# A change to a kernel

A Trainium2 kernel in raw Bass. Each change is traced through the code before it is run; then its result is given, and at the end why.

## The inputs

From the reference program:

~~~python
kernel_name = 'mk_conv_preact_d4_conv_nhwc768_r4_ed9d26'
~~~

The reference program's inputs, by name, type and shape:

~~~text
x: float32 [2, 48, 48, 192]
L0_conv_registers: float32 [16, 192]
L0_conv_qkv_w: float32 [576, 192]
L0_conv_qkv_b: float32 [576]
L0_conv_out_w: float32 [192, 192]
L0_conv_out_b: float32 [192]
L1_conv_in_proj_w: float32 [192, 192]
L1_conv_conv_w: float32 [96, 1, 3, 3]
L1_conv_conv_b: float32 [96]
L1_conv_x_proj_w: float32 [4, 44, 96]
L1_conv_dt_projs_w: float32 [4, 96, 12]
L1_conv_dt_projs_b: float32 [4, 96]
L1_conv_A_logs: float32 [384, 16]
L1_conv_Ds: float32 [384]
L1_conv_out_norm_g: float32 [96]
L1_conv_out_norm_b: float32 [96]
L1_conv_out_proj_w: float32 [192, 96]
L2_conv_in_proj_w: float32 [192, 192]
L2_conv_conv_w: float32 [96, 1, 3, 3]
L2_conv_conv_b: float32 [96]
L2_conv_x_proj_w: float32 [4, 44, 96]
L2_conv_dt_projs_w: float32 [4, 96, 12]
L2_conv_dt_projs_b: float32 [4, 96]
L2_conv_A_logs: float32 [384, 16]
L2_conv_Ds: float32 [384]
L2_conv_out_norm_g: float32 [96]
L2_conv_out_norm_b: float32 [96]
L2_conv_out_proj_w: float32 [192, 96]
L3_conv_qkv_w: float32 [192, 576]
L3_conv_qkv_b: float32 [576]
L3_conv_proj_w: float32 [192, 192]
L3_conv_proj_b: float32 [192]
L3_conv_rel_pos_h: float32 [31, 16]
L3_conv_rel_pos_w: float32 [31, 16]
~~~

## The kernel

This version passes the check below. Parts that the changes do not touch are left out, as marked.

~~~python
from contextlib import ExitStack
import numpy as np
import concourse.bass as bass
from concourse import mybir
F32 = mybir.dt.float32
F16 = mybir.dt.float16
BF16 = mybir.dt.bfloat16
ALU = mybir.AluOpType
ACT = mybir.ActivationFunctionType
AX_X = mybir.AxisListType.X
B, H, W, C = 2, 48, 48, 192
L = H * W
TOK = B * L
CP, CC = 96, 2
NH, HD = 12, 16
HPC = CP // HD
BH = B * NH
GROUPS = 32
GC = C // GROUPS
CH = 512
LCH = [(s, min(CH, L - s)) for s in range(0, L, CH)]
TCH = [(s, CH) for s in range(0, TOK, CH)]
NREG = 16
WIN = 7
PH, PW = 8, 16
NPH, NPW = H // PH, W // PW
NPT = NPH * NPW
KH, KW = PH + WIN - 1, PW + WIN - 1
CUTS = [(0, 5), (5, 5), (10, 4)]
# ... lines 30 to 35 left out
RK = 32
RW = NREL - 1
QROWS = 3 * HD + 2 * RW
KROWS = QROWS + 17
# ... lines 40 to 42 left out
    def __init__(self, eng, sem, base=0):
        self.eng, self.sem, self.base, self.n = eng, sem, base, 0
# ... lines 45 to 48 left out
class Scope:
# ... lines 50 to 58 left out
    def sb(self, name, shape, dtype=F32):
        return self.stack.enter_context(self.nc.sbuf_tensor(f"{self.name}_{name}", shape, dtype))
    def ps(self, name, shape, dtype=F32):
        return self.stack.enter_context(self.nc.psum_tensor(f"{self.name}_{name}", shape, dtype))
    def sem(self, name):
        self.sems.append(self.nc.alloc_semaphore(f"{self.name}_{name}"))
        return self.sems[-1]
    def block(self):
        return self.nc.Block()
def group_norm(nc, name, X, XN, group_mean, load=None):
    with Scope(nc, name) as s:
# ... lines 70 to 73 left out
        spread = s.sb("spread", [CP, CC * B])
# ... lines 75 to 79 left out
        loaded = s.sem("loaded")
        channel_ready, gm_ready, spread_ready, gv_ready = (
            s.sem(n) for n in ("channel", "gm", "spread", "gv"))
# ... lines 83 to 85 left out
        with s.block() as block:
            if load is not None:
                @block.sync
                def _(sp):
                    load(sp, loaded)
            @block.vector
            def _(dve):
# ... lines 93 to 108 left out
                dve.sem_inc(spread_ready, 1)
# ... lines 110 to 123 left out
            def _(pe):
                pe.wait_ge(channel_ready, 1)
                pe.matmul(gm_ps[:, 0:CC * B], group_mean[:, :], mv[:, :, 0], start=True, stop=True)\
                  .then_inc(gm_ready, 1)
                pe.wait_ge(spread_ready, 1)
                pe.matmul(gv_ps[:, 0:CC * B], group_mean[:, :], spread[:], start=True, stop=True)\
                  .then_inc(gv_ready, 1)
            @block.scalar
            def _(act):
                act.wait_ge(var_ready, 1)
                act.activation(sd[:], sd[:], ACT.Sqrt).then_inc(sd_ready, 1)
                act.wait_ge(affine_ready, 1)
                for n, (c, b) in enumerate(parts):
                    if n % 2 == 0:
                        act.activation(XN[:, c, b * L:(b + 1) * L], X[:, c, b * L:(b + 1) * L],
# ... lines 139 to 163 stand in the diff
                        mm = pe.matmul(acc[n % 4][:, 0:w], w_sb[:, k, m * CP:(m + 1) * CP],
                                       OT[:, k, at:at + w], start=k == 0, stop=k == chunks - 1)
                    mm.then_inc(ready, 1)
            @block.vector
            def _(dve):
                for n, (m, at, w) in enumerate(jobs):
                    dve.wait_ge(ready, n + 1)
                    x = X[:, m, at:at + w]
                    if bias_dram is not None:
                        dve.scalar_tensor_tensor(x, acc[n % 4][:, 0:w], b_sb[:, m:m + 1], x,
                                                 ALU.add, ALU.add).then_inc(added, 1)
                    else:
                        dve.tensor_tensor(x, acc[n % 4][:, 0:w], x, ALU.add).then_inc(added, 1)
                dve.wait_ge(added, len(jobs))
def qk_projection(nc, name, XN, wT, bias_dram, homes, regs=None, q_keep=None, early=(),
                  patches=False, copies=2):
    lch = [(at, PH * W) for at in range(0, L, PH * W)] if patches else LCH
    wide = L + (NREG if regs is not None else 0)
    with Scope(nc, name) as s:
# ... lines 183 to 189 left out
        loaded, ready, valued, rounded, split = (
            s.sem(n) for n in ("loaded", "ready", "valued", "rounded", "split"))
        stored = [s.sem(f"stored{i}") for i in range(2)]
        n_loads = 32 + (16 if regs is not None else 0)
        rows = [(q, c, b) for q in range(2) for c in range(CC) for b in range(B)]
        jobs = []
# ... lines 196 to 201 left out
        with s.block() as block:
            @block.sync
            def _(sp):
                sp.dma_start(w_sb[:], wT.rearrange("(k p) n -> p k n", p=CP)[:, :, 0:2 * C]).then_inc(loaded, 16)
                with nc.allow_non_contiguous_dma(reason="a bias column"):
                    sp.dma_start(b_sb[:], bias_dram[0:2 * C].rearrange("(c p) -> p c", p=CP))\
                      .then_inc(loaded, 16)
                if regs is not None:
                    sp.dma_start(r_sb[:], regs.rearrange("(k p) n -> p k n", p=CP)).then_inc(loaded, 16)
                for slot, (q, c, b) in enumerate(rows):
                    for load in early[slot::len(rows)]:
                        load(sp)
                    sp.wait_ge(split, per * (slot + 1))
                    for part, dst in homes(q, c, b):
                        sp.dma_start(dst, (hi, lo)[part][:, slot % 2, 0:wide]).then_inc(stored[slot % 2], 16)
                for x in stored:
                    sp.wait_ge(x, 16 * copies * len(rows) // 2)
            @block.tensor
            def _(pe):
                pe.wait_ge(loaded, n_loads)
                for n, (slot, q, c, b, at, w, is_reg) in enumerate(jobs):
                    if n >= 4:
                        pe.wait_ge(valued, n - 3)
                    for k in range(CC):
                        rhs = r_sb[:, k, :] if is_reg else XN[:, k, b * L + at:b * L + at + w]
                        mm = pe.matmul(acc[n % 4][:, 0:w], w_sb[:, k, q * C + c * CP:q * C + (c + 1) * CP],
                                       rhs, start=k == 0, stop=k == CC - 1)
                    mm.then_inc(ready, 1)
# ... lines 230 to 263 left out
            def _(act):
                for n, (slot, q, c, b, at, w, _) in enumerate(jobs):
                    act.wait_ge(valued, n + 1)
                    if slot >= 2:
                        act.wait_ge(stored[slot % 2], 16 * copies * (slot // 2))
                    act.activation(stored_order(n, hi[:, slot % 2, at:at + w]), home(n, value(n)), ACT.Copy)\
                       .then_inc(rounded, 1)
def v_projection(nc, name, XN, wT, bias_dram, V, regs=None):
    with Scope(nc, name) as s:
# ... lines 273 to 276 left out
        loaded, ready, done = s.sem("loaded"), s.sem("ready"), s.sem("done")
        n_loads = 32 + (16 if regs is not None else 0)
        jobs = [(n, 128) for n in range(TOK // 128)] + ([(TOK // 128, NREG)] if regs is not None else [])
        with s.block() as block:
            @block.sync
            def _(sp):
                sp.dma_start(w_sb[:], wT.rearrange("(k p) n -> p k n", p=CP)[:, :, 2 * C:3 * C]).then_inc(loaded, 16)
                sp.dma_start(bias[:], bias_dram[2 * C:3 * C].rearrange("(a n) -> a n", a=1).to_broadcast([128, C]))\
                  .then_inc(loaded, 16)
                if regs is not None:
                    sp.dma_start(r_sb[:], regs.rearrange("(k p) n -> p k n", p=CP)).then_inc(loaded, 16)
                sp.wait_ge(loaded, n_loads)
            @block.tensor
            def _(pe):
                pe.wait_ge(loaded, n_loads)
                for n, (tile, rows) in enumerate(jobs):
                    if n >= 4:
                        pe.wait_ge(done, n - 3)
                    for k in range(CC):
                        src = XN[:, k, tile * 128:(tile + 1) * 128] if rows == 128 else r_sb[:, k, :]
                        mm = pe.matmul(acc[n % 4][0:rows, 0:C], src, w_sb[:, k, :], start=k == 0, stop=k == CC - 1)
                    mm.then_inc(ready, 1)
            @block.vector
            def _(dve):
                dve.wait_ge(loaded, n_loads)
                for n, (tile, rows) in enumerate(jobs):
                    dve.wait_ge(ready, n + 1)
                    dve.tensor_tensor(V[0:rows, tile, :, 0:HD], acc[n % 4][0:rows, 0:C].rearrange("p (h d) -> p h d", d=HD),
                                      bias[0:rows, :].rearrange("p (h d) -> p h d", d=HD), ALU.add)\
                       .then_inc(done, 1)
                dve.wait_ge(done, len(jobs))
# ... lines 308 to 315 left out
def layer0_attention(nc, parts_dram, V, mask_d, eye_bf_d, eye, o_dram, sum_dram):
    HPB = 4
# ... lines 318 to 320 left out
    QP = NQ // 2
    WKR = WK + NREG
    PQ = PH * PW
    VO = HD + 1
    ROWS = [n * KW + (NREG if k == len(CUTS) - 1 else 0) for k, (_, n) in enumerate(CUTS)]
    LEAD = U
    JB = NH // HPB
    LOADS, STORES = 6 * 16, 8 * 16
    with Scope(nc, "l0a") as s:
# ... lines 330 to 335 left out
        P = s.sb("p", [PQ, 2, 2, WKR])
        PT = s.sb("pt", [128, 4, 2, len(CUTS), PQ])
        OS = [s.sb(f"os{i}", [128, QP, PQ]) for i in range(2)]
# ... lines 339 to 341 left out
        consts, ones_set, cleared = s.sem("consts"), s.sem("ones_set"), s.sem("cleared")
        loaded = [s.sem(f"loaded{i}") for i in range(HPB)]
        v_ready = [s.sem(f"v_ready{i}") for i in range(HPB)]
        stored = [s.sem(f"stored{i}") for i in range(2)]
# ... lines 346 to 348 left out
        def lead(eng, *sems):
            for x in sems:
                eng.sem_inc(x, LEAD)
# ... lines 352 to 357 left out
        with s.block() as block:
            @block.sync
            def _(sp):
                def load_pair(r, pair):
                    for e in (2 * pair, 2 * pair + 1):
                        row = r * (HPB * HD) + e * HD
# ... lines 364 to 389 left out
            def _(pool):
                for e in range(HPB):
                    pool.memset(VH[e][:, :, :, HD:VO], 1.0).then_inc(ones_set, 1)
                with pool.Fori(0, B) as b:
                    with pool.Fori(0, JB) as j:
                        i = pool.snap(b * JB + j)
                        for e in range(HPB):
                            pool.wait_ge(summed, i * NQ + (e // 2 + 1) * QP + LEAD - NQ)
                            for c, rows in enumerate(ROWS):
                                pool.wait_ge(ones_set, HPB)
                                pool.tensor_copy(VH[e][0:rows, :, c, 0:HD].unsqueeze(2),
                                                 V[0:rows, bass.ds(b * NPT, NPT), c, bass.ds(j * HPB + e, 1), :])\
                                    .then_inc(v_ready[e], 1)
# ... lines 403 to 501 left out
def ssm_conv(nc, name, XN, t, pre, U, UT, z_dram, eye):
# ... lines 503 to 505 left out
    with Scope(nc, name) as s:
# ... lines 507 to 517 left out
        loaded, padded, x_ready, placed, z_ready, z_moved, diag_made, taps_summed = (
            s.sem(n) for n in ("loaded", "padded", "x_ready", "placed", "z_ready", "z_moved", "diag_made",
                               "taps_summed"))
# ... lines 521 to 528 left out
        UNIT = 2 * PH
# ... lines 530 to 532 left out
        with s.block() as block:
            @block.sync
            def _(sp):
                sp.dma_start(w_sb[:], t[pre + "in_wT"].rearrange("(k p) n -> p k n", p=CP)).then_inc(loaded, 16)
                sp.dma_start(cw[:], t[pre + "conv_w"]).then_inc(loaded, 16)
                sp.dma_start(cb[:], t[pre + "conv_b"]).then_inc(loaded, 16)
                for n, (b, r) in enumerate(strips):
                    sp.wait_ge(z_moved, n + 1)
                    at = b * L + r * W
                    sp.dma_start(z_dram[:, at:at + STRIP], z[:, n % 2, :]).then_inc(z_stored[n % 2], 16)
                for x in z_stored:
                    sp.wait_ge(x, 16 * n_s // 2)
# ... lines 545 to 573 left out
            def _(pool):
                pool.memset(pad[:], 0.0).then_inc(padded, 1)
# ... lines 576 to 609 left out
            def _(dve):
# ... lines 611 to 615 left out
                for b, r in DVE_UNITS:
                    dve.wait_ge(placed, placed_for(b, r + UNIT))
                    c = image_of(conv[:, b, :])[:, r:r + UNIT, :]
                    for k in range(9):
                        src = pad[:, b, r + k // 3:r + k // 3 + UNIT, k % 3:k % 3 + W]
# ... lines 621 to 632 left out
def ssm_prepare(nc, name, t, pre, U, UT, dt_dram, du_dram, bc_dram, skip_dram):
    LEAD = 4
    with Scope(nc, name) as s:
# ... lines 636 to 648 left out
        loaded = s.sem("loaded")
# ... lines 650 to 657 left out
        stored = {k: s.sem(f"stored_{k}") for k in ("x0", "x1", *parts)}
        skipped, skip_stored, skip_own = s.sem("skipped"), s.sem("skip_stored"), s.sem("skip_own")
        STORES = {"x0": 2 * 16, "x1": 2 * 16, "t": 16, "u": 16}
        ROUNDS = {"x0": B * ND // 2, "x1": B * ND // 2, "t": B * ND, "u": B * ND}
        def lead(eng, *sems):
            for x in sems:
                eng.sem_inc(x, LEAD)
# ... lines 665 to 851 left out
        EYE = s.sb("eye", [DI, DI])
# ... lines 853 to 868 left out
        loaded = [s.sem(f"loaded{i}") for i in range(2)]
# ... lines 870 to 1065 left out
def ssm_gate(nc, name, t, pre, eye, ones_mean, y_dram, skip_dram, z_dram, YG):
# ... lines 1067 to 1069 left out
    with Scope(nc, name) as s:
# ... lines 1071 to 1082 left out
        loaded = [s.sem(f"loaded{b}") for b in range(B)]
# ... lines 1084 to 1089 left out
        jobs = [(b, r * W) for b in range(B) for r in range(0, H, PH)]
# ... lines 1091 to 1097 left out
            def _(sp):
                sp.dma_start(g[:], t[pre + "norm_g"]).then_inc(consts, 16)
                sp.dma_start(bb[:], t[pre + "norm_b"]).then_inc(consts, 16)
                for b in range(B):
                    sp.dma_start(z[:, b, :], z_dram[:, b * L:(b + 1) * L]).then_inc(z_loaded[b], 16)
                for b in range(B):
                    for dst, src in ((y, y_dram[2 * b + 1]), (yt, y_dram[2 * b + 2]), (sk, skip_dram[b])):
                        sp.dma_start(dst[:, b, :], src).then_inc(loaded[b], 16)
# ... lines 1106 to 1182 left out
def rel_terms(nc, name, QF, t, qx_dram, hx_dram):
    RG = 5
    LEAD = 16
    with Scope(nc, name) as s:
# ... lines 1187 to 1191 left out
        loaded, relative, cleared, ready, rounded, split = (
            s.sem(n) for n in ("loaded", "relative", "cleared", "ready", "rounded", "split"))
        stored = [s.sem(f"stored{i}") for i in range(2)]
        rows = [(grp, kind) for grp in range(2) for kind in range(2)]
        NR = len(rows)
        STORES = 16 * 2 * B
        NGR = RW // RG
        jobs = [(r, g) for r in range(NR) for g in range(NGR)]
        J = len(jobs)
        def lead(eng, *sems):
            for x in sems:
                eng.sem_inc(x, LEAD)
# ... lines 1204 to 1214 left out
        with s.block() as block:
            @block.sync
            def _(sp):
                sp.dma_start(table[:], t["l3_rel"][0]).then_inc(loaded, 16)
                sp.dma_start(last[:], t["l3_rel"][1]).then_inc(loaded, 16)
                for c in range(CC):
                    for r, (grp, kind) in enumerate(rows):
                        sp.wait_ge(split, c * J + (r + 1) * NGR + LEAD)
                        for b in range(B):
                            head = c * HPC + b * NH + 3 * grp
                            for part, buf in enumerate((hi, lo)):
                                if kind == 0:
                                    dst = hx_dram[head:head + 3, :, part, :]
                                    src = buf[0][:, b, :]
                                else:
                                    at = 3 * HD + part * RW
                                    dst = qx_dram[head:head + 3, at:at + RW, :]
                                    src = buf[1][3 * (RK - RW):3 * RK, b, :]
                                sp.dma_start(dst.rearrange("e k l -> k e l"), src).then_inc(stored[kind], 16)
                for x in stored:
                    sp.wait_ge(x, STORES * NR // 2 * CC + 1)
            @block.gpsimd
            def _(pool):
                for x in (hi, lo):
                    for b in range(B):
                        pool.memset(image(x[0], b)[:, RW:H, :], 0.0).then_inc(cleared, 1)
                        pool.memset(image(x[1], b)[:, :, RW:W], 0.0).then_inc(cleared, 1)
            @block.tensor
            def _(pe):
                pe.wait_ge(relative, 1)
                lead(pe, ready)
                for c in range(CC):
                    for n, (r, g) in enumerate(jobs):
                        grp, kind = rows[r]
                        q = QF[:, c, :].rearrange("p (b h w) -> p b h w", b=B, w=W)
                        pe.wait_ge(split, c * J + n - 3 + LEAD)
                        for x in range(RG):
                            at = g * RG + x
                            rhs = q[:, :, at, :] if kind == 0 else q[:, :, :, at]
                            lhs = table[:, kind, grp, RW - 1 - at:RW - 1 - at + RK, :].rearrange("p k e -> p (k e)")
                            mm = pe.matmul(acc[n % 4][:, x * B * H:(x + 1) * B * H], lhs, rhs, start=True, stop=True)
                        mm.then_inc(ready, 1)
            @block.scalar
            def _(act):
                lead(act, rounded)
                for x in stored:
                    act.sem_inc(x, 1)
                act.wait_ge(cleared, 4 * B)
                for c in range(CC):
                    for n, (r, g) in enumerate(jobs):
                        kind = rows[r][1]
                        act.wait_ge(ready, c * J + n + 1 + LEAD)
                        if g == 0:
                            act.wait_ge(stored[kind], c * (STORES * NR // 2) + r // 2 * STORES + 1)
                        act.activation(home(n, hi), banked(n), ACT.Copy).then_inc(rounded, 1)
            @block.vector
            def _(dve):
                lead(dve, split)
                dve.wait_ge(loaded, 32)
                dve.tensor_tensor(table[:], table[:], last[:], ALU.subtract).then_inc(relative, 1)
                dve.wait_ge(cleared, 4 * B)
                for c in range(CC):
# ... lines 1277 to 1283 stand in the diff
    KT = L // 128
    NQC = len(LCH)
    PAIRS = KT // 2
    SPH = NQC * PAIRS
    ST = HPB * SPH
    RG = 8 * W
    NRG = L // RG
# ... lines 1291 to 1302 stand in the diff
        VH = [s.sb(f"vh{i}", [128, KT, ONE]) for i in range(HPB)]
        P = s.sb("p", [128, NP, 2, CH])
        MX = s.sb("mx", [128, HPB, KT, NRG])
        M = s.sb("m", [128, KT])
# ... lines 1307 to 1312 stand in the diff
        o_ps = s.ps("o", [128, CH])
        consts, cleared = s.sem("consts"), s.sem("cleared")
# ... lines 1315 to 1321 stand in the diff
        units = []
        for e in range(HPB):
            for x in range(SPH):
                if x == FOLD_AT:
                    units.append(("fold", e - 1))
                units.append(("score", e * SPH + x))
        NU = len(units)
        unit_of = {u: n for n, u in enumerate(units)}
# ... lines 1330 to 1334 left out
        for e in range(HPB):
            for q, (qc, a, n) in enumerate(QUADS):
                last = e * SPH + qc * PAIRS + a + n - 1
# ... lines 1338 to 1353 left out
        def before_loop():
            for h in range(2):
                for slot in range(SPH if h == 0 else AHEAD):
                    for place in range(3):
                        for pos, what in mx_at.get((slot, place), []):
                            if (h, what[0]) != (0, "turn"):
                                yield h * NX + pos + (1 if h == 0 and pos < TURN_AT else 0), h, pos, what
        def variant(g):
            return max(g - (NRG - VAR), 0)
        def lead(eng, *sems):
            for x in sems:
                eng.sem_inc(x, START.get(x, LEAD))
        def load_head(sp, head, buf):
            sp.dma_start(K[buf][0:3 * HD, :], kx_dram[bass.ds(head, 1), :, :].rearrange("a r l -> (a r) l"))\
              .then_inc(loaded[buf], 16)
            for v in range(VAR):
                sp.dma_start(Q[buf][0:QROWS, v, :], qx_dram[bass.ds(head, 1), :, :].rearrange("a r l -> (a r) l"))\
                  .then_inc(loaded[buf], 16)
                sp.dma_start(Q[buf][QROWS:QROWS + 16, v, :],
                             hx_dram[bass.ds(head, 1), v * 8:(v + 1) * 8, :, :].rearrange("a r p l -> (a r p) l"))\
                  .then_inc(loaded[buf], 16)
        def load_shift(sp, buf):
# ... lines 1376 to 1388 stand in the diff
                for i in range(HPB):
                    sp.dma_start(K[i][3 * HD:KROWS, :], t["l3_places"]).then_inc(consts, 16)
                sp.dma_start(SEL[:], t["l3_sel"]).then_inc(consts, 16)
                for h in range(2):
                    load_head(sp, h, h)
                sp.wait_ge(mx_taken, NX + TURN_AT + 1 + LEAD)
                load_shift(sp, 0)
                with sp.Fori(0, NI) as i:
                    for e in range(HPB):
# ... lines 1398 to 1408 stand in the diff
                    sp.wait_ge(shift_loaded[b], SHIFTS * (NI + (1 if b < 1 else 0)))
            @block.gpsimd
            def _(pool):
                for i in range(HPB):
# ... lines 1413 to 1434 stand in the diff
                    out = mx_ps[bank]
                    if what[0] == "turn":
                        pe.transpose(out[0:KT, 0:128], M[:], eye[:, :]).then_inc(mx_made, 1)
                    else:
                        qt, g = divmod(what[1], NRG)
                        rows = KROWS - 1
                        pe.matmul(out[:, 0:RG], Q[h % HPB][0:rows, variant(g), qt * 128:(qt + 1) * 128],
                                  K[h % HPB][0:rows, g * RG:(g + 1) * RG], start=True, stop=True)\
                          .then_inc(mx_made, 1)
                def maxima(i, g, place):
                    for h, pos, what in stream(g, place):
                        if pos == 0:
                            pe.wait_ge(loaded[h % HPB], i * LOADS + (h // HPB + 1) * LOADS)
                        if what[0] == "turn":
                            pe.wait_ge(m_made, i * HPB + (h + LEAD))
                        mx_pass(i * (HPB * NX) + (h * NX + pos), h, (h + pos) % NR, what)
                def score(i, g, y):
                    e, x = divmod(g, SPH)
                    at, w = LCH[x // PAIRS]
                    n = unit_of["score", g]
                    if y == 0:
                        if x == 0:
                            pe.wait_ge(shift_loaded[e], i * SHIFTS + SHIFTS)
# ... lines 1458 to 1463 left out
                def values(i, e, q):
# ... lines 1465 to 1470 left out
                    if a == 0:
                        pe.wait_ge(o_taken, i * (HPB * NQC) + (e * NQC + qc + LEAD))
# ... lines 1473 to 1479 left out
                def fold(i, e, n):
                    pe.wait_ge(exped, i * NU + (n - 1 + LEAD))
                    pe.wait_ge(o_taken, i * (HPB * NQC) + ((e + 1) * NQC + LEAD))
# ... lines 1483 to 1489 left out
                pe.wait_ge(loaded[0], LOADS)
                pe.wait_ge(loaded[1], LOADS)
                for number, h, pos, what in before_loop():
                    if what[0] == "turn":
                        pe.wait_ge(m_made, h + LEAD)
# ... lines 1495 to 1512 left out
            def _(act):
                lead(act, exped, o_taken, out_stored)
                def take_o(i, e, qc):
                    at, w = LCH[qc]
                    act.wait_ge(summed, i * (HPB * NQD) + (e * NQD + (qc + 1) * (NQD // NQC) + LEAD))
                    act.activation(OS[:, at:at + w], o_ps[:, 0:w], ACT.Copy).then_inc(o_taken, 1)
                def take_out(i, e, n):
                    at, w = LCH[-1]
                    act.wait_ge(scored, i * NU + (n + 1 + LEAD))
                    act.wait_ge(out_stored, i * (HPB * STORES) + ((e + 1) * STORES + LEAD))
                    act.activation(OUT[:, 0, :], s_ps[n % 2][:, 0, :], ACT.Copy)
                    act.activation(OUT[0:32, 1, 0:w], s_ps[n % 2][0:32, 1, 0:w], ACT.Copy).then_inc(exped, 1)
                with act.Fori(0, NI) as i:
                    for g in range(ST):
                        e, x = divmod(g, SPH)
                        w = LCH[x // PAIRS][1]
                        if x == FOLD_AT:
# ... lines 1530 to 1532 left out
                        before = quad_of[g - NP] + 1 if g >= NP else quad_of[g - NP + ST] + 1 - HPB * NQD
                        act.wait_ge(summed, i * (HPB * NQD) + (before + LEAD))
                        act.activation(P[:, g % NP, :, 0:w], s_ps[n % 2][:, :, 0:w], ACT.Exp).then_inc(exped, 1)
                        for f, qc in ends_at.get(g, []):
                            take_o(i, f, qc)
                for g in range(2):
                    for f, qc in ends_at.get(g, []):
                        take_o(NI, f, qc)
# ... lines 1541 to 1547 stand in the diff
                        dve.tensor_scalar(M16[:], mx_ps[bank][0:KT, 0:128], -1.0, None, ALU.mult).then_inc(mx_taken, 1)
                    else:
                        qt, g = divmod(what[1], NRG)
                        dve.tensor_reduce(MX[:, h % HPB, qt, g:g + 1], mx_ps[bank][:, 0:RG], AX_X, ALU.max)\
                           .then_inc(mx_taken, 1)
                def join(number, h):
                    dve.wait_ge(mx_taken, number + LEAD)
                    dve.tensor_reduce(M[:], MX[:, h % HPB, :, :], AX_X, ALU.max).then_inc(m_made, 1)
                for number, h, pos, what in before_loop():
                    if h == 1 and pos == JOIN_AT:
                        join(NX, 0)
                    mx_take(number, h, number % NR, what)
                with dve.Fori(0, NI) as i:
                    for g in range(ST):
                        for place in range(3):
                            for h, pos, what in stream(g, place):
                                if pos == JOIN_AT:
                                    join(i * (HPB * NX) + h * NX, h - 1)
# ... lines 1566 to 1571 stand in the diff
        INV = s.sb("inv", [128, BH * L // 128])
        SPREAD = s.sb("spread", [CP, CC, TOK])
        RAW = s.sb("raw", [CP, CC, TOK]) if patches else OT
        sums_loaded, inverted, inv_stored, divided = (s.sem(n) for n in (
            "sums_loaded", "inverted", "inv_stored", "divided"))
        rows = [(c, b) for c in range(CC) for b in range(B)]
        loaded = [s.sem(f"loaded{i}") for i in range(len(rows))]
        spread = [s.sem(f"spread{i}") for i in range(len(rows))]
        flat = lambda d: d[:, :].rearrange("a l -> (a l)").rearrange("(p n) -> p n", p=128)
        with s.block() as block:
            @block.sync
            def _(sp):
                sp.dma_start(SUMS[:], flat(sum_dram)).then_inc(sums_loaded, 16)
                for r, (c, b) in enumerate(rows):
                    for part, src in o_rows(c, b):
                        sp.dma_start(RAW[part, c, b * L:(b + 1) * L], src).then_inc(loaded[r], 16)
                sp.wait_ge(inverted, 1)
                sp.dma_start(flat(inv_dram), INV[:]).then_inc(inv_stored, 16)
                sp.wait_ge(inv_stored, 16)
                for r, (c, b) in enumerate(rows):
                    for h in range(HPC):
                        head = b * NH + c * HPC + h
                        sp.dma_start(SPREAD[h * HD:(h + 1) * HD, c, b * L:(b + 1) * L],
                                     inv_dram[head:head + 1, :].to_broadcast([HD, L])).then_inc(spread[r], 16)
            @block.vector
            def _(dve):
                dve.wait_ge(sums_loaded, 16)
                dve.reciprocal(INV[:], SUMS[:]).then_inc(inverted, 1)
                for r, (c, b) in enumerate(rows):
                    dve.wait_ge(loaded[r], 16 * len(o_rows(c, b)))
                    dve.wait_ge(spread[r], 16 * HPC)
                    strips = NPH if patches else 1
                    for g in range(strips):
                        tokens = slice(b * L + g * (L // strips), b * L + (g + 1) * (L // strips))
                        home, raw, inv = OT[:, c, tokens], RAW[:, c, tokens], SPREAD[:, c, tokens]
                        if patches:
                            home = home.rearrange("p (h x w) -> p x h w", x=NPW, w=PW)
                            raw, inv = (m.rearrange("p (x h w) -> p x h w", x=NPW, w=PW) for m in (raw, inv))
                        dve.tensor_tensor(home, raw, inv, ALU.mult).then_inc(divided, 1)
                dve.wait_ge(divided, len(rows) * (NPH if patches else 1))
def build(nc, t, out):
    with ExitStack() as outer:
        g = Scope(nc, "g")
        outer.enter_context(g)
        X = g.sb("x", [CP, CC, TOK])
        group_mean = g.sb("group_mean", [CP, CP])
        eye = g.sb("eye", [128, 128])
        ones_mean = g.sb("ones_mean", [DI, DI])
        def dram(name, shape, dtype):
            return nc.dram_tensor(name, shape, dtype, kind="Internal").ap()
        def load(sp, sem):
# ... lines 1623 to 1627 left out
            sp.dma_start(eye[:], t["eye"]).then_inc(sem, 16)
            sp.dma_start(ones_mean[:], t["ones_mean"]).then_inc(sem, 16)
        load.total = 16 * (CC * B + 3)
        with Scope(nc, "l0") as s0:
            parts = [[dram(f"l0_{w}{p}", [B * C, LK], F16) for p in range(2)] for w in "qk"]
            v_dram = dram("l0_values", [TOK + 128, C], F32)
            o_dram = dram("l0_out", [B * C, L], F32)
            sum_dram = dram("l0_sums", [BH, L], F32)
            inv_dram = dram("l0_inverses", [BH, L], F32)
            V = s0.sb("v", [110, B * NPT, len(CUTS), NH, HD])
            v_stored, v_loaded = s0.sem("v_stored"), s0.sem("v_loaded")
            def patch_loads():
                def transfer(dst, src):
                    return lambda sp: sp.dma_start(dst.rearrange("p h e -> p (h e)"), src).then_inc(v_loaded, 16)
                loads = []
                reg_at = CUTS[-1][1] * KW
                for b in range(B):
                    for p in range(NPT):
                        _, (kr, kc), _ = window_of(p)
                        for c, (r0, nr) in enumerate(CUTS):
                            src = v_dram[b * L:(b + 1) * L, :].rearrange("(h w) e -> h w e", w=W)
# ... lines 1649 to 1653 left out
            with Scope(nc, "l0n") as sn:
                XN = sn.sb("xn", [CP, CC, TOK])
# ... lines 1656 to 1661 left out
                        def _(sp):
                            half = TOK // 256
                            for k in range(2):
                                sp.dma_start(
                                    v_dram[0:TOK, :].rearrange("(n p) e -> p n e", p=128)[:, k * half:(k + 1) * half, :],
                                    VT[:, k * half:(k + 1) * half, :, :].rearrange("p n h e -> p n (h e)"))\
                                  .then_inc(v_stored, 16)
                            sp.dma_start(v_dram[TOK:TOK + NREG, :],
                                         VT[0:NREG, TOK // 128, :, :].rearrange("p h e -> p (h e)")).then_inc(v_stored, 16)
                            sp.wait_ge(v_stored, 48)
# ... lines 1672 to 1678 left out
                def _(sp):
                    sp.wait_ge(v_loaded, 16 * B * NPT * (len(CUTS) + 1))
            layer0_attention(nc, parts, V, t["l0_mask"], t["eye_bf"], eye, o_dram, sum_dram)
        with Scope(nc, "l0o") as so:
            OT = so.sb("ot", [CP, CC, TOK])
            load_output(nc, "l0t", lambda c, b: [(slice(0, CP), o_dram[b * C + c * CP:b * C + (c + 1) * CP, :])],
                        sum_dram, inv_dram, OT, patches=True)
            out_projection(nc, "l0p", X, OT, t["l0_owT"], t["L0_conv_out_b"], CP, CC)
        for layer in (1, 2):
# ... lines 1688 to 1691 left out
            du_dram = dram(pre + "dup", [B * ND, 3, DI, L], BF16)
            bc_dram = dram(pre + "bcp", [B * ND * 2, NS, L], F32)
            y_dram = dram(pre + "y", [B * 2 + 1, DI, L], F32)
            with Scope(nc, pre + "u") as su:
                U = su.sb("u", [DI, B, L])
                UT = su.sb("ut", [DI, B, L])
                with Scope(nc, pre + "n") as sn:
                    XN = sn.sb("xn", [CP, CC, TOK])
                    group_norm(nc, f"gn{layer}", X, XN, group_mean)
                    ssm_conv(nc, pre + "conv", XN, t, pre, U, UT, z_dram, eye)
                ssm_prepare(nc, pre + "prep", t, pre, U, UT, dt_dram, du_dram, bc_dram, skip_dram)
            ssm_scan(nc, pre + "scan", t, pre, dt_dram, du_dram, bc_dram, y_dram)
            with Scope(nc, pre + "o") as so:
                YG = so.sb("yg", [DI, 1, TOK])
                ssm_gate(nc, pre + "gate", t, pre, eye, ones_mean, y_dram, skip_dram, z_dram, YG)
                out_projection(nc, pre + "proj", X, YG, t[pre + "owT"], None, DI, 1)
        qx_dram = dram("l3_qx", [BH, QROWS, L], F16)
        kx_dram = dram("l3_kx", [BH, 3 * HD, L], F16)
# ... lines 1710 to 1716 stand in the diff
            return [(part, x[heads, j * HD:(j + 1) * HD, :]) for j, part in enumerate(order)]
        with Scope(nc, "l3") as s3:
            V = s3.sb("v", [128, TOK // 128, NH, HD])
            with Scope(nc, "l3q") as sq:
                QF = sq.sb("qf", [CP, CC, TOK])
                with Scope(nc, "l3n") as sn:
                    XN = sn.sb("xn", [CP, CC, TOK])
                    group_norm(nc, "gn3", X, XN, group_mean)
# ... lines 1725 to 1745 stand in the diff
    p = np.arange(CP)
    k["group_mean"] = (p[:, None] // GC == p[None, :] // GC).astype(np.float32) / GC
    k["ones_mean"] = np.full((DI, DI), 1.0 / DI, np.float32)
    ch = np.arange(DI)[:, None, None] % 32
    k["pick"] = (ch == 8 * np.arange(4)[None, :, None] + np.arange(128)[None, None] // NS).astype(bf16)
    col = np.arange(32)[None, None]
    k["state_sum"] = (col == 8 * np.arange(4)[None, :, None] + np.arange(128)[:, None, None] // NS).astype(np.float32)
    places = np.zeros((KROWS - 3 * HD, L), np.float16)
    key, row, col = np.arange(L), np.arange(L) // W, np.arange(L) % W
    for part in range(2):
        on = col >= FAR
        places[part * RW + col[on] - FAR, key[on]] = 1
        on = row >= H - RK
        places[2 * RW + 2 * (row[on] % 8) + part, key[on]] = 1
# ... lines 1760 to 1796 left out
        for head in range(HPC):
# ... lines 1798 to 1827 left out
~~~

## The check

Each version is built for the chip and then run in the instruction-level simulator with its race detector on. The run must end, and the outputs must be finite and agree with the reference within bounds. A version can fail by a data race, a semaphore race, a deadlock, NaN or inf, wrong values, a read of memory that it has not written, or a refusal by the build. The simulator fills memory that was never written with NaN and refuses most reads of bytes that still belong to an earlier tile.

## Change 1, to the kernel above

~~~diff
--- before.py
+++ after.py
@@ -139,25 +139,37 @@
                                        ACT.Identity, scale=rstd[:, n:n + 1], bias=shift[:, n:n + 1])\
                            .then_inc(xn_act, 1)
                 act.wait_ge(xn_act, 2)
-def out_projection(nc, name, X, OT, wT, bias_dram, rows, chunks):
+def out_projection(nc, name, X, OT, wT, bias_dram, rows, chunks, o_rows=None, out=None):
     with Scope(nc, name) as s:
         w_sb = s.sb("w", [rows, chunks, C])
         b_sb = s.sb("b", [CP, CC])
         acc = [s.ps(f"acc{i}", [CP, CH]) for i in range(4)]
-        loaded, ready, added = s.sem("loaded"), s.sem("ready"), s.sem("added")
-        jobs = [(m, at, w) for m in range(CC) for at, w in TCH]
+        loaded, ready, added, stored = (s.sem(n) for n in ("loaded", "ready", "added", "stored"))
+        o_loaded = [s.sem(f"o_loaded{b}") for b in range(B)]
+        jobs = [(m, at, w) for at, w in TCH for m in range(CC)]
         with s.block() as block:
             @block.sync
             def _(sp):
+                if o_rows is not None:
+                    for b in range(B):
+                        for c in range(chunks):
+                            sp.dma_start(OT[:, c, b * L:(b + 1) * L], o_rows(c, b)).then_inc(o_loaded[b], 16)
                 sp.dma_start(w_sb[:], wT.rearrange("(k p) n -> p k n", p=rows)).then_inc(loaded, 16)
                 if bias_dram is not None:
                     with nc.allow_non_contiguous_dma(reason="a bias column"):
                         sp.dma_start(b_sb[:], bias_dram.rearrange("(c p) -> p c", p=CP)).then_inc(loaded, 16)
                 sp.wait_ge(loaded, 32 if bias_dram is not None else 16)
+                if out is not None:
+                    for n, (m, at, w) in enumerate(jobs):
+                        sp.wait_ge(added, n + 1)
+                        sp.dma_start(out[m * CP:(m + 1) * CP, at:at + w], X[:, m, at:at + w]).then_inc(stored, 16)
+                    sp.wait_ge(stored, 16 * len(jobs))
             @block.tensor
             def _(pe):
                 pe.wait_ge(loaded, 32 if bias_dram is not None else 16)
                 for n, (m, at, w) in enumerate(jobs):
+                    if o_rows is not None:
+                        pe.wait_ge(o_loaded[(at + w - 1) // L], 16 * chunks)
                     if n >= 4:
                         pe.wait_ge(added, n - 3)
                     for k in range(chunks):
@@ -1277,7 +1289,7 @@
                     for n, (r, g) in enumerate(jobs):
                         dve.wait_ge(rounded, c * J + n + 1 + LEAD)
                         dve.tensor_tensor(home(n, lo), banked(n), home(n, hi), ALU.subtract).then_inc(split, 1)
-def layer3_attention(nc, t, qx_dram, kx_dram, hx_dram, V, eye, o_dram, sum_dram):
+def layer3_attention(nc, t, qx_dram, kx_dram, hx_dram, V, eye, o_dram, sum_dram, inv_dram):
     LEAD = 160
     HPB = 3
     NI = BH // HPB
@@ -1291,12 +1303,12 @@
     VAR = RK // 8
     NMX = KT * NRG
     NR = 3
-    AHEAD, FOLD_AT, JOIN_AT, TURN_AT = 8, 6, 2, 6
+    AHEAD, FOLD_AT, JOIN_AT, TURN_AT, INVERT_AT = 8, 6, 2, 6, 20
     QUADS = [(qc, a, min(2, PAIRS - a)) for qc in range(NQC) for a in range(0, PAIRS, 2)]
     NQD = len(QUADS)
     ONE = 2 * HD
     NP = 5
-    LOADS, SHIFTS, STORES = 16 * (2 * VAR + 1), 16 * VAR, 16 * 2 * NQC
+    LOADS, SHIFTS, STORES = 16 * (2 * VAR + 1), 16 * VAR, 16 * NQC
     with Scope(nc, "l3a") as s:
         Q = [s.sb(f"q{i}", [KROWS, VAR, L], F16) for i in range(HPB)]
         K = [s.sb(f"k{i}", [KROWS, L], F16) for i in range(HPB)]
@@ -1307,6 +1319,10 @@
         M16 = s.sb("m16", [KT, 128], F16)
         OS = s.sb("os", [128, L])
         OUT = s.sb("out", [128, 2, CH])
+        SUMS = s.sb("sums", [128, KT])
+        INV = s.sb("inv", [128, KT])
+        SPREAD = s.sb("spread", [128, 2, CH])
+        NORM = s.sb("norm", [128, 2, CH])
         SEL = s.sb("sel", [128, 32])
         s_ps = [s.ps(f"s{i}", [128, 2, CH]) for i in range(2)]
         mx_ps = [s.ps(f"mx{i}", [128, CH]) for i in range(NR)]
@@ -1315,7 +1331,9 @@
         loaded = [s.sem(f"loaded{i}") for i in range(HPB)]
         v_ready = [s.sem(f"v_ready{i}") for i in range(HPB)]
         shift_loaded = [s.sem(f"shift_loaded{i}") for i in range(HPB)]
-        out_stored = s.sem("out_stored")
+        sums_stored, sums_loaded, inverted, inv_stored, inv_spread, divided, out_stored = (
+            s.sem(n) for n in ("sums_stored", "sums_loaded", "inverted", "inv_stored", "inv_spread", "divided",
+                               "out_stored"))
         scored, exped, summed, o_taken, mx_made, mx_taken, m_made = (
             s.sem(n) for n in ("scored", "exped", "summed", "o_taken", "mx_made", "mx_taken", "m_made"))
         START = {summed: LEAD - 2, o_taken: LEAD - 1, mx_made: LEAD + 1, mx_taken: LEAD + 1}
@@ -1376,13 +1394,27 @@
             for v in range(VAR):
                 sp.dma_start(Q[buf][KROWS - 1:KROWS, v, :].rearrange("a (t q) -> a t q", q=128), M16[:, :])\
                   .then_inc(shift_loaded[buf], 16)
-        def store_out(sp, row):
+        def pieces(tile):
             for j in range(NQC):
                 at, w = LCH[j]
-                src = OUT[32 * (j % 4):32 * (j % 4) + 32, j // 4, 0:w]
+                yield at, w, tile[32 * (j % 4):32 * (j % 4) + 32, j // 4, 0:w]
+        def store_out(sp, row, count):
+            for at, w, src in pieces(OUT):
+                sp.dma_start(sum_dram[bass.ds(row, 1), at:at + w], src[HD:HD + 1, :]).then_inc(sums_stored, 16)
+            sp.wait_ge(sums_stored, count * STORES + LEAD)
+            sp.dma_start(SUMS[:], sum_dram[bass.ds(row, 1), :].rearrange("a (p n) -> (a p) n", p=128))\
+              .then_inc(sums_loaded, 16)
+            sp.wait_ge(inverted, count + LEAD)
+            sp.dma_start(inv_dram[bass.ds(row, 1), :].rearrange("a (p n) -> (a p) n", p=128), INV[:])\
+              .then_inc(inv_stored, 16)
+            sp.wait_ge(inv_stored, count * 16 + LEAD)
+            for at, w, dst in pieces(SPREAD):
+                sp.dma_start(dst[0:HD, :], inv_dram[bass.ds(row, 1), at:at + w].to_broadcast([HD, w]))\
+                  .then_inc(inv_spread, 16)
+            sp.wait_ge(divided, count + LEAD)
+            for at, w, src in pieces(NORM):
                 sp.dma_start(o_dram[bass.ds(row, 1), :, at:at + w].rearrange("a d l -> (a d) l"), src[0:HD, :])\
                   .then_inc(out_stored, 16)
-                sp.dma_start(sum_dram[bass.ds(row, 1), at:at + w], src[HD:HD + 1, :]).then_inc(out_stored, 16)
         with s.block() as block:
             @block.sync
             def _(sp):
@@ -1398,11 +1430,11 @@
                         sp.wait_ge(scored, i * NU + (score_unit(e * SPH - 1) + 1 + LEAD))
                         load_head(sp, (i * HPB + e + 2) % BH, (e + 2) % HPB)
                         sp.wait_ge(exped, i * NU + (unit_of["fold", e - 1] + 1 + LEAD))
-                        store_out(sp, i * HPB + e)
+                        store_out(sp, i * HPB + e, i * HPB + (e + 1))
                         sp.wait_ge(mx_taken, i * (HPB * NX) + ((e + 2) * NX + TURN_AT + 1 + LEAD))
                         load_shift(sp, (e + 1) % HPB)
                 sp.wait_ge(exped, NI * NU + 1 + LEAD)
-                store_out(sp, BH)
+                store_out(sp, BH, BH + 1)
                 sp.wait_ge(out_stored, STORES * (BH + 1) + LEAD)
                 for b in range(HPB):
                     sp.wait_ge(loaded[b], LOADS * (NI + (1 if b < 2 else 0)))
@@ -1413,22 +1445,31 @@
                     pool.memset(VH[i][:], 0.0).then_inc(cleared, 1)
                 pool.memset(P[:], 0.0).then_inc(cleared, 1)
                 pool.memset(OS[:], 0.0).then_inc(cleared, 1)
-                pool.wait_ge(cleared, HPB + 2)
+                pool.memset(SPREAD[:], 0.0).then_inc(cleared, 1)
+                pool.wait_ge(cleared, HPB + 3)
                 for i in range(HPB):
                     pool.memset(VH[i][:, :, HD:ONE], 1.0).then_inc(cleared, 1)
+                for x in (sums_stored, sums_loaded, inv_stored, inv_spread, divided):
+                    pool.sem_inc(x, LEAD)
+                def divide(count):
+                    pool.wait_ge(inv_spread, count * STORES + LEAD)
+                    pool.wait_ge(out_stored, count * STORES - STORES + LEAD)
+                    pool.tensor_tensor(NORM[:], OUT[:], SPREAD[:], ALU.mult).then_inc(divided, 1)
                 with pool.Fori(0, B) as b:
                     with pool.Fori(0, NH // HPB) as j:
                         i = pool.snap(b * (NH // HPB) + j)
                         for e in range(HPB):
-                            pool.wait_ge(cleared, 2 * HPB + 2)
+                            divide(i * HPB + (e + 1))
+                            pool.wait_ge(cleared, 2 * HPB + 3)
                             pool.wait_ge(summed, i * (HPB * NQD) + ((e + 1 - HPB) * NQD + LEAD))
                             pool.tensor_copy(VH[e][:, :, 0:HD].unsqueeze(2),
                                              V[:, bass.ds(b * KT, KT), bass.ds(j * HPB + e, 1), :])\
                                 .then_inc(v_ready[e], 1)
+                divide(BH + 1)
             @block.tensor
             def _(pe):
                 pe.wait_ge(consts, 16 * (HPB + 1))
-                pe.wait_ge(cleared, 2 * HPB + 2)
+                pe.wait_ge(cleared, 2 * HPB + 3)
                 lead(pe, scored, summed, mx_made)
                 def mx_pass(number, h, bank, what):
                     pe.wait_ge(mx_taken, number + (LEAD + 1 - NR))
@@ -1541,7 +1582,11 @@
                 take_out(NI, -1, 0)
             @block.vector
             def _(dve):
-                lead(dve, m_made, mx_taken)
+                lead(dve, m_made, mx_taken, inverted)
+                def invert(count):
+                    dve.wait_ge(sums_loaded, count * 16 + LEAD)
+                    dve.wait_ge(inv_stored, count * 16 - 16 + LEAD)
+                    dve.reciprocal(INV[:], SUMS[:]).then_inc(inverted, 1)
                 def mx_take(number, h, bank, what):
                     dve.wait_ge(mx_made, number + (LEAD + 1))
                     if what[0] == "turn":
@@ -1566,6 +1611,9 @@
                                 if what[0] == "turn":
                                     dve.wait_ge(shift_loaded[(h - 2) % HPB], i * SHIFTS + ((h - 2) // HPB + 1) * SHIFTS)
                                 mx_take(i * (HPB * NX) + (h * NX + pos), h, (h + pos) % NR, what)
+                        if g % SPH == INVERT_AT:
+                            invert(i * HPB + (g // SPH + 1))
+                invert(BH + 1)
 def load_output(nc, name, o_rows, sum_dram, inv_dram, OT, patches=False):
     with Scope(nc, name) as s:
         SUMS = s.sb("sums", [128, BH * L // 128])
@@ -1710,7 +1758,7 @@
         hx_dram = dram("l3_hx", [BH, RK, 2, L], F16)
         ox_dram = dram("l3_out", [BH + 1, HD, L], F32)
         sum_dram = dram("l3_sums", [BH + 1, L], F32)
-        inv_dram = dram("l3_inverses", [BH, L], F32)
+        inv_dram = dram("l3_inverses", [BH + 1, L], F32)
         def l3_homes(q, c, b):
             heads = slice(b * NH + c * HPC, b * NH + (c + 1) * HPC)
             x, order = ((qx_dram, (0, 0, 1)), (kx_dram, (0, 1, 0)))[q]
@@ -1725,21 +1773,13 @@
                     v_projection(nc, "l3v", XN, t["l3_wT"], t["l3_b"], V)
                     qk_projection(nc, "l3qk", XN, t["l3_wT"], t["l3_b"], l3_homes, q_keep=QF, copies=3)
                 rel_terms(nc, "l3r", QF, t, qx_dram, hx_dram)
-            layer3_attention(nc, t, qx_dram, kx_dram, hx_dram, V, eye, ox_dram, sum_dram)
+            layer3_attention(nc, t, qx_dram, kx_dram, hx_dram, V, eye, ox_dram, sum_dram, inv_dram)
         with Scope(nc, "l3o") as so:
             OT = so.sb("ot", [CP, CC, TOK])
             def l3_rows(c, b):
                 head = b * NH + c * HPC + 1
-                return [(slice(0, CP), ox_dram[head:head + HPC, :, :].rearrange("h d l -> (h d) l"))]
-            load_output(nc, "l3l", l3_rows, sum_dram[1:BH + 1, :], inv_dram, OT)
-            out_projection(nc, "l3p", X, OT, t["l3_pwT"], t["l3_pb"], CP, CC)
-        stored = g.sem("stored")
-        with nc.Block() as block:
-            @block.sync
-            def _(sp):
-                for c in range(CC):
-                    sp.dma_start(out[c * CP:(c + 1) * CP, :], X[:, c, :]).then_inc(stored, 16)
-                sp.wait_ge(stored, 16 * CC)
+                return ox_dram[head:head + HPC, :, :].rearrange("h d l -> (h d) l")
+            out_projection(nc, "l3p", X, OT, t["l3_pwT"], t["l3_pb"], CP, CC, l3_rows, out)
 def shape_constants():
     bf16 = mybir.dt.np(BF16)
     k = {}
~~~

### Trace

1. The diff, in order.
- `out_projection` gains `o_rows` and `out`, semaphores `stored` and `o_loaded[b]`, a chunk-major job order, loads of `OT` and stores of `X`.
- `layer3_attention` gains `inv_dram`, `INVERT_AT = 20`, `STORES = 16 * NQC`, and buffers `SUMS`, `INV`, `SPREAD`, `NORM`.
- Six semaphores join `out_stored`.
- `store_out` becomes a chain: sums out, sums in, inverse out, inverse spread, normalised rows out. It now takes a `count`.
- The Pool program gains a memset of `SPREAD` (so the `cleared` totals rise by one), leads on five semaphores, and `divide(count)` ahead of each `VH[e]` copy and after the loop.
- The Vector program gains `invert(count)` at `g % SPH == 20` and once after the loop.
- `build` grows `inv_dram` to `BH + 1` rows, drops `load_output` for layer 3 and drops the final store block.

2. `out_projection`. With `TCH` holding 9 chunks and `CC = 2`, there are 18 jobs. Job 0 is (0, 0, 512) and waits `o_loaded[0] >= 32`: two DMAs of 16 for b = 0. Chunk 4 covers 2048..2559, so `(at + w - 1) // L` = 2559 // 2304 = 1, and it waits only `o_loaded[1]`. The b = 0 half was already waited by PE at job 0, so both halves are ordered. The last chunk gives 4607 // 2304 = 1. The layer 1 and 2 calls pass no `o_rows`, so those waits fall away.

3. Does the store of `X` read finished data? Job n's add carries `.then_inc(added, 1)`, Sync waits `added >= n + 1`, and adds come from one engine in job order. `stored >= 288` closes the tail that the removed block held. `o_rows` now returns one AP, and `OT` is loaded from `ox_dram`, which attention's `sp.wait_ge(out_stored, STORES * (BH + 1) + LEAD)` completes. This place closes.

4. Space. In bytes per partition: Q 55296, K 13824, VH 6912, P 20480, MX 1296, M/M16/SEL 456, OS 9216, OUT 4096, new 72 + 72 + 4096 + 4096 = 8336, X 36864, V 27648, and small constants near 1.3 KB. That is about 185.7 KB in decimal units, against about 208 KiB usable by the Trainium skill's SBUF page. It fits.

5. New operands. `NORM = OUT * SPREAD` runs on Pool with all three in SBUF, legal. `SPREAD` is zeroed whole, then rows 0..15 of each 32-row piece are overwritten by DMA. `SUMS[128, 18]` holds 2304 values, which matches one `sum_dram` row. `take_out` fills only `OUT[0:32, 1, 0:w]`, with w = 256, while `divide` reads all of `OUT[:, 1, :]`. Partitions 32..127 of half 1 and columns 256..511 have no writer among the printed lines. Hidden lines may initialise `OUT`, so this stays an open question of unwritten bytes. Whether it is ever reached depends on the order of the loop.

6. Counts. `pieces` yields 5, so `sums_stored`, `inv_spread` and `out_stored` each gain 80 per head, equal to `STORES`. `sums_loaded` and `inv_stored` gain 16. The first `divide(1)` waits `inv_spread >= 80 + 160` and `out_stored >= 160`. The leads come from Pool for five, Scalar for `out_stored`, Vector for `inverted`. The values agree.

7. What must happen before `divide(1)` returns? On Sync, trip i = 0, e = 0, `store_out(sp, 0, 1)` stands behind `sp.wait_ge(exped, ... unit_of["fold", e - 1] + 1 + LEAD)`. Units are score 0..5 and then ("fold", -1), since `FOLD_AT = 6`; the fold is unit 6 and the wait is `exped >= 167`. Scalar must finish exps 0..5 and `take_out` for the fold.

8. What does exp 5 need? `NP = 5`, so for g = 5 `before = quad_of[0] + 1` = 1, and Scalar waits `summed >= 161`. `summed` starts at LEAD - 2 = 158. Two quads carried from the notional previous trip raise it to 160; the third increment is quad 0 of head 0. `QUADS` has 25 entries and quad 0 covers score slots 0 and 1, so the reuse wait is on head 0's own first value matmuls.

9. Do those matmuls need Pool? They multiply P by `VH[0]`. Its values are written only by `pool.tensor_copy(VH[e][:, :, 0:HD]...)`, whose signal is `v_ready[e]`; the memsets before it leave zeros and ones. The body of `values` is partly left out, so the exact `v_ready` wait is not visible. `v_ready` has no printed waiter elsewhere, and this operand is what it guards.

10. Where is that copy now? Pool's trip for e = 0 reads `divide(i * HPB + (e + 1))`, then the waits on `cleared` and `summed`, then the copy. The copy's own `summed` wait is 1 - 3 = -2 heads, 160 - 50 = 110, already met. Only `divide(1)` stands in front, and Pool takes its stream in order. It waits for `inv_spread >= 240`, posted by the fourth stage of `store_out(0, 1)`.

11. The chain closed as a ring: Pool `divide(1)` waits for Sync's spread DMAs; Sync waits for the fold unit in `exped`; Scalar reaches the fold only after exp 5; exp 5 waits for quad 0; quad 0 needs `VH[0]`, which waits for Pool. PE meets it too: two carried quads imply values trail the scores by two or three slots, so quad 0 (last slot 1) is issued near g = 3 or 4, before the fold at slot 6.

12. Could the leads break the ring? `inv_spread` gets LEAD = 160 only, and the wait is 240, so five real spread DMAs are required. No pre-loop copy of `VH` is printed. The same shape holds at head h: `divide(h + 1)` needs the fold of head h - 1 in slot 6 of head h, while `VH` for head h is wanted before that slot. Head 0 is enough to stop.

13. `invert(1)` at g = 20 lies beyond the stop and is not the cause. The unwritten part of `OUT` from step 5 would be read inside `divide`, after its waits, so it is not reached. The ring does not depend on timing. A hidden element is the `v_ready` wait; that it is missing is a less likely reading. The forecast is a deadlock in the first trip of layer 3's attention loop.

Verdict before the run: it deadlocks (chance of passing: 4 in 100).

### Result

The version deadlocked.

~~~text
DeadlockException: Deadlock detected!
simulate(): machine quiescent with 6 timeline(s) still parked — deadlock:
  Core 0: PL waits for SP, SP waits for ACT, ACT waits for PE, PE waits for PL.
  The program has branches, so an instruction said to be still to come may never run.
  Core 0: PL is stuck at I-24669 (RegisterAlu, just before kernel.py:1457): l3a_inv_spread (Sem115) is 160 and must be >= 240. SP I-24315 (DMACopy, kernel.py:1412) would add 16, but comes 15 instructions after I-30362, where SP is stuck; 19 more instructions would add to it.
  Core 0: SP is stuck at I-30362 (FusedRegOps, just before kernel.py:1403): l3a_exped (Sem119) is 164 and must be >= 167. ACT I-27502 (Activation, kernel.py:1576) adds 1 on each pass of its loop, and ACT is stuck in that loop at I-27527; 138 more instructions would add to it.
  Core 0: ACT is stuck at I-27527 (EventSemaphore, just before kernel.py:1576): l3a_scored (Sem118) is 164 and must be >= 165. PE I-25044 (Matmult, kernel.py:1501) adds 1 on each pass of its loop, and PE is stuck in that loop at I-30421; 138 more instructions would add to it.
  Core 0: PE is stuck at I-30421 (FusedRegOps, just before kernel.py:1518): l3a_v_ready0 (Sem105) is 0 and must be >= 1. PL I-24678 (TensorCopy, kernel.py:1465) would add 1, but comes 5 instructions after I-24669, where PL is stuck.
  Core 0: DVE is stuck at I-28694 (TensorReduce, kernel.py:1596): l3a_mx_made (Sem122) is 298 and must be >= 299. PE I-25043 (Matmult, kernel.py:1482) adds 1 on each pass of its loop, and PE is stuck in that loop at I-30421; 326 more instructions would add to it.
~~~

## Trying a fix

Step 11 found the ring. PL is held in `divide` (`l3a_inv_spread` 160, needs 240), SP at `l3a_exped` 164 of 167, and PE at `l3a_v_ready0` 0, which settles the wait left open. The repair must run each `VH[e]` copy before `divide`; step 5's unwritten `OUT` bytes also need filling.

~~~diff
--- before.py
+++ after.py
@@ -1444,8 +1444,9 @@
                 for i in range(HPB):
                     pool.memset(VH[i][:], 0.0).then_inc(cleared, 1)
-                pool.memset(P[:], 0.0).then_inc(cleared, 1)
-                pool.memset(OS[:], 0.0).then_inc(cleared, 1)
+                pool.memset(P[:], 1.0).then_inc(cleared, 1)
+                pool.memset(OS[:], 1.0).then_inc(cleared, 1)
                 pool.memset(SPREAD[:], 0.0).then_inc(cleared, 1)
-                pool.wait_ge(cleared, HPB + 3)
+                pool.memset(OUT[:], 0.0).then_inc(cleared, 1)
+                pool.wait_ge(cleared, HPB + 4)
                 for i in range(HPB):
                     pool.memset(VH[i][:, :, HD:ONE], 1.0).then_inc(cleared, 1)
@@ -1460,15 +1461,15 @@
                         i = pool.snap(b * (NH // HPB) + j)
                         for e in range(HPB):
-                            divide(i * HPB + (e + 1))
-                            pool.wait_ge(cleared, 2 * HPB + 3)
+                            pool.wait_ge(cleared, 2 * HPB + 4)
                             pool.wait_ge(summed, i * (HPB * NQD) + ((e + 1 - HPB) * NQD + LEAD))
                             pool.tensor_copy(VH[e][:, :, 0:HD].unsqueeze(2),
                                              V[:, bass.ds(b * KT, KT), bass.ds(j * HPB + e, 1), :])\
                                 .then_inc(v_ready[e], 1)
+                            divide(i * HPB + (e + 1))
                 divide(BH + 1)
             @block.tensor
             def _(pe):
                 pe.wait_ge(consts, 16 * (HPB + 1))
-                pe.wait_ge(cleared, 2 * HPB + 3)
+                pe.wait_ge(cleared, 2 * HPB + 4)
                 lead(pe, scored, summed, mx_made)
                 def mx_pass(number, h, bank, what):
~~~

Each copy now precedes the division that needs its head's fold, and the next copy follows `invert` at slot 20, ahead of its first use. Clearing `OUT` covers the bytes `divide` reads; `cleared` totals rise by one. Row 0, a dummy, had zero sums, hence an infinite reciprocal and 0 times inf; ones in `P` and `OS` make its sums positive. Left-out PE lines remain the main risk; passing is likely. Chance of passing: 82 in 100.

The patched version passed the check.

The run confirms that the ring is gone; the patched version was not run on a chip. The patch cures the fault. The division that now stands directly behind a head's copy does not need that head's own fold, as the try says: it needs the previous head's fold, which is issued in slot 6 of the copy's head. Unlike in the version before the change, the next head's copy still waits behind that `divide`. By the printed lines the three copies could also stand in a loop of their own ahead of the three divides; that was not run. The `OUT`, `P` and `OS` memsets were not tested alone, and row 0's zero sums rest partly on left-out lines.

## Why change 1 failed

Rule, from the code and confirmed by the message: a wait earlier in an engine's stream must not need work that depends on a later instruction of that stream. Before the change only the waits on `cleared` and `summed` stood ahead of Pool's copy, and Sync stored `OUT` directly.

A chip would hang too: the semaphore waits are unsatisfiable on every schedule, which the Trainium skill's page on debugging hangs names as a usual cause (not run).

The trace in hindsight. The forecast was right. Steps 10 and 11 decided it.

The ring in step 11 runs through exp 5's `summed` wait, which the code supports. The message stops Scalar earlier, at unit 4's score, the direct PE path that the step also gives.

Step 9 rested on the left-out body of `values`; the message's line on PE settles it. Step 11's place "near g = 3 or 4" was an estimate; PE stopped after scores 0 to 3.

Step 5's doubt about unwritten parts of `OUT` was not reached in the failing run. The patched version clears `OUT` first, so `divide` reads written bytes there. The trace did not ask what `reciprocal` makes of the dummy row's sums; the patched version starts `P` and `OS` at 1.0 for that, and no run showed that fault.

To carry over. When a new wait is put into an engine's loop ahead of an existing producer, follow that wait through each engine, on the first trip and on a later one, and check that none of them needs a count of the signal that only the producer now standing behind it can post. A lead covers only its own amount: compare it with the first wait value.
